# A change to a kernel

A Trainium2 kernel in Tile for eight cores. Each change is traced through the code before it is run; then its result is given, and at the end why.

## The inputs

From the reference program:

~~~python
kernel_name = 'mk_adaln_d1_jaxref_r8_b84751'
~~~

The reference program's inputs, by name, type and shape, before any split over the cores:

~~~text
L0_attn_x: bfloat16 [16, 512, 128]
L0_attn_Wq: bfloat16 [128, 128]
L0_attn_bq: bfloat16 [128]
L0_attn_Wk: bfloat16 [128, 128]
L0_attn_bk: bfloat16 [128]
L0_attn_Wv: bfloat16 [128, 128]
L0_attn_bv: bfloat16 [128]
L0_attn_Wo: bfloat16 [128, 128]
L0_attn_bo: bfloat16 [128]
L0_attn_orf: bfloat16 [32, 8]
L0_ffn_gate_W: bfloat16 [128, 8]
L0_ffn_gate_b: bfloat16 [8]
L0_ffn_W1: bfloat16 [8, 128, 512]
L0_ffn_b1: bfloat16 [8, 512]
L0_ffn_W2: bfloat16 [8, 512, 128]
L0_ffn_b2: bfloat16 [8, 128]
L0_c: bfloat16 [16, 128]
L0_wmod: bfloat16 [128, 768]
~~~

## The kernel

This version passes the check below.

~~~python
import numpy as np
import ml_dtypes
from concourse import mybir
BF = mybir.dt.bfloat16
F32 = mybir.dt.float32
F16 = mybir.dt.float16
ALU = mybir.AluOpType
ACTF = mybir.ActivationFunctionType
AX = mybir.AxisListType
def input_shard_spec():
    m = ("core_a", "core_b", "hbm")
    return {"L0_attn_x": (m, None, None), "L0_c": (m, None)}
def _const_table():
    c = np.zeros((128, 128 + 128 + 128 + 32), np.float32)
    c[:, 0:128] = np.eye(128)
    k = np.arange(128)
    c[:, 128:256] = (k[:, None] < k[None, :])
    hd = (k // 8) % 4
    hm = k // 32
    c[:, 256:384] = hd[:, None] == hm[None, :]
    dd = np.arange(32) // 8
    c[:, 384:416] = hm[:, None] == dd[None, :]
    return c.astype(ml_dtypes.bfloat16)
def kernel(tc, ins, outs):
    nc = tc.nc
    V, S, G, T = nc.vector, nc.scalar, nc.gpsimd, nc.tensor
    out = outs[0]
    S8 = float(8.0 ** -0.25)
    x_d = ins["L0_attn_x"]
    import contextlib
    with contextlib.ExitStack() as st:
        cst = st.enter_context(tc.tile_pool(name="cst", bufs=1))
        wk = st.enter_context(tc.tile_pool(name="wk", bufs=2))
        ps = st.enter_context(tc.psum_pool(name="ps", bufs=4))
        psf = st.enter_context(tc.psum_pool(name="psf", bufs=2))
        x_sb = cst.tile([128, 2, 4, 128], BF, name="x_sb")
        ct = cst.tile([128, 416], BF, name="ct")
        ctab = nc.inline_tensor(_const_table(), name="consts")
        rows = cst.tile([5, 128], BF, name="rows")
        wmod = cst.tile([128, 768], BF, name="wmod")
        wraw = cst.tile([128, 4, 128], BF, name="wraw")
        orf = cst.tile([32, 8], BF, name="orf")
        bo_r = cst.tile([1, 128], BF, name="bo_r")
        gw = cst.tile([128, 8], BF, name="gw")
        gb_r = cst.tile([1, 8], BF, name="gb_r")
        w1 = cst.tile([128, 8, 512], BF, name="w1")
        w2 = cst.tile([128, 8, 4, 128], BF, name="w2")
        b1 = cst.tile([4, 8, 128], BF, name="b1")
        b2 = cst.tile([1, 1024], BF, name="b2")
        nc.sync.dma_start(out=x_sb[:, 0], in_=x_d[0].rearrange("(p t) d -> p t d", p=128))
        G.dma_start(out=ct[:], in_=ctab[:, :])
        S.dma_start(out=rows[3:5, :], in_=ins["L0_c"][:, :])
        nc.sync.dma_start(out=wmod[:], in_=ins["L0_wmod"][:, :])
        for i, n in enumerate("qkv"):
            nc.sync.dma_start(out=wraw[:, i], in_=ins[f"L0_attn_W{n}"][:, :])
            G.dma_start(out=rows[i:i + 1, :], in_=ins[f"L0_attn_b{n}"][:].rearrange("(o d) -> o d", o=1))
        nc.sync.dma_start(out=orf[:], in_=ins["L0_attn_orf"][:, :])
        nc.sync.dma_start(out=wraw[:, 3], in_=ins["L0_attn_Wo"][:, :])
        nc.sync.dma_start(out=x_sb[:, 1], in_=x_d[1].rearrange("(p t) d -> p t d", p=128))
        G.dma_start(out=bo_r[:], in_=ins["L0_attn_bo"][:].rearrange("(o d) -> o d", o=1))
        G.dma_start(out=gw[:], in_=ins["L0_ffn_gate_W"][:, :])
        G.dma_start(out=gb_r[:], in_=ins["L0_ffn_gate_b"][:].rearrange("(o d) -> o d", o=1))
        nc.sync.dma_start(out=w1[:], in_=ins["L0_ffn_W1"][:, :, :].rearrange("e d f -> d e f"))
        for e in range(0, 8, 4):
            nc.sync.dma_start(out=w2[:, e:e + 4].rearrange("p e c d -> p (e c) d"),
                              in_=ins["L0_ffn_W2"][e:e + 4].rearrange("e (c f) d -> f (e c) d", f=128))
        G.dma_start(out=b1[:], in_=ins["L0_ffn_b1"][:, :].rearrange("e (c f) -> c e f", c=4))
        G.dma_start(out=b2[:], in_=ins["L0_ffn_b2"][:, :].rearrange("(o e) d -> o (e d)", o=1))
        ident = ct[:, 0:128]
        upper = ct[:, 128:256]
        mask = ct[:, 256:384]
        maskT = ct[:, 384:416]
        ones = cst.tile([128, 128], BF, name="ones")
        V.memset(ones[:], 1.0)
        ones16 = cst.tile([128, 128], F16, name="ones16")
        V.memset(ones16[:], 1.0)
        epsl = cst.tile([128, 1], F32, name="epsl")
        V.memset(epsl[:], 1e-5)
        epsc = cst.tile([128, 128], BF, name="epsc")
        V.memset(epsc[:], 1e-6)
        iota = cst.tile([128, 1024], F16, name="iota")
        G.iota(iota[:], pattern=[[1, 1024]], base=0, channel_multiplier=0, allow_small_or_imprecise_dtypes=True)
        slotid = cst.tile([128, 8], F32, name="slotid")
        G.iota(slotid[:], pattern=[[128, 8]], base=0, channel_multiplier=1, allow_small_or_imprecise_dtypes=True)
        e128 = cst.tile([128, 4, 8], F32, name="e128")
        G.iota(e128[:], pattern=[[0, 4], [128, 8]], base=0, channel_multiplier=0, allow_small_or_imprecise_dtypes=True)
        desc = cst.tile([128, 4, 8], F32, name="desc")
        G.iota(desc[:], pattern=[[0, 4], [-1, 8]], base=8, channel_multiplier=0, allow_small_or_imprecise_dtypes=True)
        sel4 = cst.tile([4, 512], BF, name="sel4")
        G.memset(sel4[:], 1.0)
        G.affine_select(out=sel4[:], in_=sel4[:], compare_op=ALU.is_ge, fill=0.0, base=0, pattern=[[1, 512]], channel_multiplier=-128)
        G.affine_select(out=sel4[:], in_=sel4[:], compare_op=ALU.is_ge, fill=0.0, base=127, pattern=[[-1, 512]], channel_multiplier=128)
        identf = cst.tile([128, 128], F32, name="identf")
        V.tensor_copy(identf[:], ident)
        negh = cst.tile([128, 128], BF, name="negh")
        V.tensor_scalar(negh[:], mask, -0.5, None, ALU.mult)
        pt = ps.tile([128, 5], BF, name="mm", tag="mm")
        T.transpose(pt[:], rows[:], ident[0:5, 0:5])
        colv = cst.tile([128, 5], F32, name="colv")
        V.tensor_copy(colv[:], pt[:])
        th = cst.tile([128, 2], F32, name="th")
        S.activation(th[:], colv[:, 3:5], ACTF.Tanh, scale=0.5)
        sg = cst.tile([128, 2], F32, name="sg")
        V.tensor_scalar(sg[:], th[:], 0.5, 0.5, ALU.mult, ALU.add)
        sc = cst.tile([128, 2], BF, name="sc")
        V.tensor_tensor(sc[:], sg[:], colv[:, 3:5], ALU.mult)
        scb = cst.tile([128, 2, 128], BF, name="scb")
        V.tensor_copy(scb[:], sc[:, :, None].to_broadcast([128, 2, 128]))
        pm = ps.tile([128, 6, 2], F32, name="mm", tag="mm")
        for j in (0, 1, 3, 4):
            T.matmul(pm[:, j, :], lhsT=wmod[:, j * 128:(j + 1) * 128], rhs=sc[:], start=(j == 0), stop=True, skip_group_check=True)
        mod = cst.tile([128, 6, 2], F32, name="mod")
        for j in (0, 3):
            V.tensor_copy(mod[:, j], pm[:, j])
            V.tensor_scalar(mod[:, j + 1], pm[:, j + 1], 1.0, None, ALU.add)
        pg = ps.tile([128, 2, 2, 128], F32, name="mm", tag="mm")
        for b in range(2):
            for i, j in enumerate((2, 5)):
                T.matmul(pg[:, b, i, :], lhsT=scb[:, b, :], rhs=wmod[:, j * 128:(j + 1) * 128], start=True, stop=True)
        gsign = cst.tile([128, 2, 2, 128], F32, name="gsign")
        V.tensor_scalar(gsign[:], pg[:], 0.0, 2.0, ALU.is_ge, ALU.mult)
        gabs = cst.tile([128, 2, 2, 128], F32, name="gabs")
        S.activation(gabs[:], pg[:], ACTF.Abs)
        V.tensor_scalar(gabs[:], gabs[:], 0.25, None, ALU.max)
        gB = cst.tile([128, 2, 2, 128], F32, name="gB")
        V.scalar_tensor_tensor(gB[:], gsign[:], -1.0, gabs[:], ALU.add, ALU.mult)
        pw = ps.tile([128, 4, 128], BF, name="mm", tag="mm")
        for i in range(4):
            T.transpose(pw[:, i, :], wraw[:, i, :], ident)
        wT = cst.tile([128, 4, 128], BF, name="wT")
        S.copy(wT[:], pw[:])
        bqk = cst.tile([128, 2], F32, name="bqk")
        V.tensor_scalar(bqk[:], colv[:, 0:2], S8, None, ALU.mult)
        orep = cst.tile([32, 16, 8], BF, name="orep")
        V.tensor_copy(orep[:], orf[:, None, :].to_broadcast([32, 16, 8]))
        irep = cst.tile([32, 4, 32], BF, name="irep")
        V.tensor_copy(irep[:], ct[0:32, None, 0:32].to_broadcast([32, 4, 32]))
        po = ps.tile([128, 128], F32, name="mm", tag="mm")
        T.matmul(po[:], lhsT=orep[:].rearrange("p a b -> p (a b)"), rhs=irep[:].rearrange("p a b -> p (a b)"), start=True, stop=True)
        orfbd = cst.tile([128, 128], BF, name="orfbd")
        V.tensor_tensor(orfbd[:], po[:], mask, ALU.mult)
        wo = cst.tile([128, 2, 128], BF, name="wo")
        gabo = cst.tile([128, 2, 128], F32, name="gabo")
        bvb = cst.tile([128, 128], BF, name="bvb")
        V.tensor_copy(bvb[:], colv[:, 2:3].to_broadcast([128, 128]))
        pb = ps.tile([128, 128], F32, name="mm", tag="mm")
        T.matmul(pb[:], lhsT=bvb[:], rhs=wT[:, 3, :], start=True, stop=False)
        T.matmul(pb[:], lhsT=ones[0:1, :], rhs=bo_r[:], start=False, stop=True)
        for b in range(2):
            V.tensor_tensor(wo[:, b], wT[:, 3], gB[:, b, 0], ALU.mult)
            V.tensor_tensor(gabo[:, b], pb[:], gB[:, b, 0], ALU.mult)
        gwm = cst.tile([128, 2, 8], F32, name="gwm")
        gwf = cst.tile([128, 8], F32, name="gwf")
        V.tensor_copy(gwf[:], gw[:])
        sbb = cst.tile([128, 2, 128], F32, name="sbb")
        gbf = cst.tile([1, 8], F32, name="gbf")
        V.tensor_copy(gbf[:], gb_r[:])
        onesf = cst.tile([1, 128], F32, name="onesf")
        V.memset(onesf[:], 1.0)
        gbias = cst.tile([128, 2, 8], F32, name="gbias")
        for b in range(2):
            V.tensor_scalar(gwm[:, b], gw[:], mod[:, 4, b:b + 1], None, ALU.mult)
            V.tensor_copy(sbb[:, b], mod[:, 3, b:b + 1].to_broadcast([128, 128]))
            pgb = ps.tile([128, 8], F32, name="mm", tag="mm")
            T.matmul(pgb[:], lhsT=sbb[:, b], rhs=gwf[:], start=True, stop=False)
            T.matmul(pgb[:], lhsT=onesf[:], rhs=gbf[:], start=False, stop=True)
            V.tensor_copy(gbias[:, b], pgb[:])
        def layernorm(src, dst, b, nm):
            stt = wk.tile([128, 4, 6], F32, name=f"st{nm}")
            mv = wk.tile([128, 4, 2], F32, name=f"mv{nm}")
            rstd = wk.tile([128, 4], F32, name=f"rs{nm}")
            for t in range(4):
                V.bn_stats(stt[:, t], src[:, t])
            for t in range(4):
                V.bn_aggr(mv[:, t], stt[:, t])
            S.activation(rstd[:], mv[:, :, 1], ACTF.Ln, bias=epsl[:, 0:1])
            S.activation(rstd[:], rstd[:], ACTF.Exp, scale=-0.5)
            for t in range(4):
                V.tensor_scalar(dst[:, t], src[:, t], mv[:, t, 0:1], rstd[:, t:t + 1], ALU.subtract, ALU.mult)
        def attention(b):
            hn = wk.tile([128, 4, 128], BF, name="hn")
            layernorm(x_sb[:, b], hn, b, "a")
            ph = ps.tile([128, 512], BF, name="mm", tag="mm")
            for t in range(4):
                T.transpose(ph[:, t * 128:(t + 1) * 128], hn[:, t, :], ident)
            hT = wk.tile([128, 512], BF, name="hT")
            S.activation(hT[:], ph[:], ACTF.Identity, bias=mod[:, 0, b:b + 1], scale=mod[:, 1, b:b + 1])
            ys = []
            for i in range(2):
                pq = ps.tile([128, 512], F32, name="mm", tag="mm")
                T.matmul(pq[:], lhsT=wT[:, i, :], rhs=hT[:], start=True, stop=True)
                y = wk.tile([128, 2, 512], BF, name=f"y{i}")
                S.activation(y[:, 0], pq[:], ACTF.Identity, bias=bqk[:, i:i + 1], scale=S8)
                V.tensor_tensor(y[:, 1], y[:, 0], y[:, 0], ALU.mult)
                ys.append(y)
            pv = ps.tile([128, 4, 128], F32, name="mm", tag="mm")
            for t in range(4):
                T.matmul(pv[:, t], lhsT=hT[:, t * 128:(t + 1) * 128], rhs=wT[:, 2, :], start=True, stop=True)
            vx = wk.tile([128, 4, 4, 33], BF, name="vx")
            G.memset(vx[:, :, :, 32:33], 1.0)
            V.tensor_copy(vx[:, :, :, 0:32], pv[:].rearrange("p t (g d) -> p t g d", g=4))
            y = ys[1]
            kf = wk.tile([128, 4, 4, 128], BF, name="kf")
            fp = [psf.tile([128, 2, 4, 128], F32, name="feat", tag="feat") for _ in range(2)]
            for t in range(4):
                for which, w in ((0, orfbd), (1, negh)):
                    for g in range(4):
                        r = slice(32 * g, 32 * g + 32)
                        T.matmul(fp[g // 2][:, g % 2, t, :], lhsT=y[r, which, t * 128:(t + 1) * 128], rhs=w[r, :],
                                 start=(which == 0), stop=(which == 1))
            for i in range(2):
                S.activation(kf[:, 2 * i:2 * i + 2], fp[i][:], ACTF.Exp)
            pkv = ps.tile([128, 4, 33], F32, name="mm", tag="mm")
            for t in range(4):
                T.matmul(pkv[:].rearrange("p g d -> p (g d)"), lhsT=epsc[:], rhs=vx[:, t].rearrange("p g d -> p (g d)"),
                         start=(t == 0), stop=False, skip_group_check=True)
            for g in range(4):
                for t in range(4):
                    T.matmul(pkv[:, g], lhsT=kf[:, g, t, :], rhs=vx[:, t, g], start=False, stop=(g == 3 and t == 3), skip_group_check=True)
            nw = wk.tile([128, 4, 32], BF, name="nw")
            dw = wk.tile([128, 4, 32], BF, name="dw")
            mb = maskT[:, None, :].to_broadcast([128, 4, 32])
            V.tensor_tensor(nw[:], pkv[:, :, 0:32], mb, ALU.mult)
            V.tensor_tensor(dw[:], pkv[:, :, 32:33].to_broadcast([128, 4, 32]), mb, ALU.mult)
            y = ys[0]
            qf = wk.tile([128, 4, 512], BF, name="qf")
            fp = [psf.tile([128, 2, 512], F32, name="feat", tag="feat") for _ in range(2)]
            for which, w in ((0, orfbd), (1, negh)):
                for g in range(4):
                    r = slice(32 * g, 32 * g + 32)
                    T.matmul(fp[g // 2][:, g % 2, :], lhsT=w[r, :], rhs=y[r, which, :], start=(which == 0), stop=(which == 1))
            for i in range(2):
                S.activation(qf[:, 2 * i:2 * i + 2], fp[i][:], ACTF.Exp)
                V.tensor_scalar(qf[:, 2 * i:2 * i + 2], qf[:, 2 * i:2 * i + 2], 1e-6, None, ALU.add)
            pn = ps.tile([128, 512], F32, name="mm", tag="mm")
            pd = ps.tile([128, 512], F32, name="mm", tag="mm")
            for wgt, pp in ((nw, pn), (dw, pd)):
                for g in range(4):
                    T.matmul(pp[32 * g:32 * g + 32, :], lhsT=wgt[:, g, :], rhs=qf[:, g, :], start=True, stop=True)
            rd = wk.tile([128, 512], F32, name="rd")
            V.reciprocal(rd[:], pd[:])
            aT = wk.tile([128, 512], BF, name="aT")
            V.tensor_tensor(aT[:], pn[:], rd[:], ALU.mult)
            xb = wk.tile([128, 4, 128], F32, name="xb")
            G.tensor_tensor(xb[:], x_sb[:, b], gabo[:, b][:, None, :].to_broadcast([128, 4, 128]), ALU.add)
            px = ps.tile([128, 4, 128], F32, name="mm", tag="mm")
            for t in range(4):
                T.matmul(px[:, t], lhsT=aT[:, t * 128:(t + 1) * 128], rhs=wo[:, b, :], start=True, stop=True)
            x1 = wk.tile([128, 4, 128], F32, name="x1")
            V.tensor_tensor(x1[:], px[:], xb[:], ALU.add)
            return x1
        def route(b, x1):
            h2 = wk.tile([128, 4, 128], F32, name="h2")
            layernorm(x1, h2, b, "b")
            h2b = wk.tile([128, 4, 128], BF, name="h2b")
            G.tensor_copy(h2b[:], h2[:])
            pt_ = ps.tile([128, 512], F32, name="mm", tag="mm")
            for t in range(4):
                T.transpose(pt_[:, t * 128:(t + 1) * 128], h2[:, t, :], identf[:])
            h2T = wk.tile([128, 512], F32, name="h2T")
            S.copy(h2T[:], pt_[:])
            pl = ps.tile([128, 4, 8], F32, name="mm", tag="mm")
            for t in range(4):
                T.matmul(pl[:, t], lhsT=h2T[:, t * 128:(t + 1) * 128], rhs=gwm[:, b], start=True, stop=True)
            lg = wk.tile([128, 4, 8], F32, name="lg")
            V.tensor_tensor(lg[:], pl[:], gbias[:, b][:, None, :].to_broadcast([128, 4, 8]), ALU.add)
            mx = wk.tile([128, 4], F32, name="mx")
            V.tensor_reduce(mx[:], lg[:], AX.X, ALU.max)
            eq = wk.tile([128, 4, 8], F32, name="eq")
            V.tensor_tensor(eq[:], lg[:], mx[:, :, None].to_broadcast([128, 4, 8]), ALU.is_ge)
            V.tensor_tensor(eq[:], eq[:], desc[:], ALU.mult)
            V.tensor_reduce(mx[:], eq[:], AX.X, ALU.max)
            oh = wk.tile([128, 4, 8], BF, name="oh")
            V.tensor_tensor(oh[:], eq[:], mx[:, :, None].to_broadcast([128, 4, 8]), ALU.is_equal)
            pp = ps.tile([128, 4, 8], F32, name="mm", tag="mm")
            T.matmul(pp[:].rearrange("p t e -> p (t e)"), lhsT=upper, rhs=oh[:].rearrange("p t e -> p (t e)"), start=True, stop=False, skip_group_check=True)
            for j in range(1, 4):
                T.matmul(pp[:, j:4].rearrange("p t e -> p (t e)"), lhsT=ones[:], rhs=oh[:, 0:4 - j].rearrange("p t e -> p (t e)"),
                         start=False, stop=(j == 3), skip_group_check=True)
            pe = wk.tile([128, 4, 8], F32, name="pe")
            V.tensor_tensor(pe[:], pp[:], e128[:], ALU.add)
            V.tensor_tensor(pe[:], pe[:], oh[:], ALU.mult)
            pos = wk.tile([128, 4], F32, name="pos")
            V.tensor_reduce(pos[:], pe[:], AX.X, ALU.add)
            P = wk.tile([128, 4, 1024], BF, name="P")
            for t in range(4):
                V.tensor_scalar(P[:, t], iota[:], pos[:, t:t + 1], None, ALU.is_equal)
            dg = wk.tile([128, 4, 128], F16, name="dg")
            for t in range(4):
                V.tensor_scalar(dg[:, t], ident, pos[:, t:t + 1], None, ALU.mult)
            ppb = ps.tile([128, 512], F32, name="mm", tag="mm")
            T.matmul(ppb[:], lhsT=ones16[:], rhs=dg[:].rearrange("p t k -> p (t k)"), start=True, stop=True)
            posb = wk.tile([128, 512], F16, name="posb")
            S.copy(posb[:], ppb[:])
            PT = wk.tile([128, 8, 512], BF, name="PT")
            for e in range(8):
                V.tensor_scalar(PT[:, e], posb[:], slotid[:, e:e + 1], None, ALU.is_equal)
            return h2b, P, PT
        def moe(b, x1, h2b, P, PT):
            xs = wk.tile([128, 2, 512], BF, name="xs")
            for hf in range(2):
                pxs = ps.tile([128, 512], F32, name="mm", tag="mm")
                for t in range(4):
                    T.matmul(pxs[:], lhsT=h2b[:, t], rhs=P[:, t, hf * 512:(hf + 1) * 512], start=(t == 0), stop=(t == 3))
                V.tensor_scalar(xs[:, hf], pxs[:], mod[:, 4, b:b + 1], mod[:, 3, b:b + 1], ALU.mult, ALU.add)
            ysb = wk.tile([128, 8, 128], BF, name="ysb")
            for hf in range(2):
                gT = wk.tile([128, 4, 4, 128], BF, name="gT")
                hp = [psf.tile([128, 2, 4, 128], F32, name="feat", tag="feat") for _ in range(2)]
                for q in range(4):
                    e = hf * 4 + q
                    T.matmul(hp[q // 2][:, q % 2].rearrange("p c s -> p (c s)"), lhsT=b1[:, e, :], rhs=sel4[:], start=True, stop=False, skip_group_check=True)
                for q in range(4):
                    e = hf * 4 + q
                    for c in range(4):
                        T.matmul(hp[q // 2][:, q % 2, c], lhsT=w1[:, e, c * 128:(c + 1) * 128], rhs=xs[:, hf, q * 128:(q + 1) * 128],
                                 start=False, stop=(c == 3), skip_group_check=True)
                for i in range(2):
                    S.activation(gT[:, 2 * i:2 * i + 2], hp[i][:], ACTF.Gelu)
                py = ps.tile([128, 4, 128], F32, name="mm", tag="mm")
                T.matmul(py[:].rearrange("p q d -> p (q d)"), lhsT=ones[0:1, :], rhs=b2[:, hf * 512:(hf + 1) * 512], start=True, stop=False, skip_group_check=True)
                for q in range(4):
                    e = hf * 4 + q
                    for c in range(4):
                        T.matmul(py[:, q], lhsT=gT[:, q, c, :], rhs=w2[:, e, c, :], start=False, stop=(q == 3 and c == 3), skip_group_check=True)
                V.tensor_tensor(ysb[:, hf * 4:hf * 4 + 4], py[:], gB[:, b, 1][:, None, :].to_broadcast([128, 4, 128]), ALU.mult)
            pc = ps.tile([128, 4, 128], F32, name="mm", tag="mm")
            for t in range(4):
                for e in range(8):
                    T.matmul(pc[:, t], lhsT=PT[:, e, t * 128:(t + 1) * 128], rhs=ysb[:, e, :], start=(e == 0), stop=(e == 7))
            ost = wk.tile([128, 4, 128], BF, name="ost")
            V.tensor_tensor(ost[:], pc[:], x1[:], ALU.add)
            return ost
        x1s = [attention(b) for b in range(2)]
        rts = [route(b, x1s[b]) for b in range(2)]
        for b in range(2):
            ost = moe(b, x1s[b], *rts[b])
            every = cst.tile([128, 8, 512], BF, name=f"every{b}")
            with tc.collective(replica_groups=[list(range(8))], shared_outs=[every[:]], sems=1) as cc:
                (recv,) = cc.sems
                inc = cc.remote_dma_broadcast_einops(every[:], ost[:].rearrange("p t d -> p (t d)"), remote_sem=recv, repeat="R p f -> S p R f")
                cc.wait_inc(recv, 16, acquire=[every[:]])
            nc.sync.dma_start(out=out.rearrange("(r b) (p t) d -> b p r (t d)", b=2, p=128)[b], in_=every[:])
~~~

## The check

Each version is built for the chip and then run in the instruction-level simulator with its race detector on. The run must end, and the outputs must be finite and agree with the reference within bounds. A version can fail by a data race, a semaphore race, a deadlock, NaN or inf, wrong values, a read of memory that it has not written, or a refusal by the build. The simulator fills memory that was never written with NaN and refuses most reads of bytes that still belong to an earlier tile. Tile gives a tile its slot at its first write; tiles of one tag take their slots in the order in which the code first writes them, while other ready work may be reordered; a deadlock over slots is found when the kernel is built.

## Change 1, to the kernel above

~~~diff
--- before.py
+++ after.py
@@ -10,8 +10,9 @@
 def input_shard_spec():
     m = ("core_a", "core_b", "hbm")
     return {"L0_attn_x": (m, None, None), "L0_c": (m, None)}
+NCT = 1152
 def _const_table():
-    c = np.zeros((128, 128 + 128 + 128 + 32), np.float32)
+    c = np.zeros((128, NCT), np.float32)
     c[:, 0:128] = np.eye(128)
     k = np.arange(128)
     c[:, 128:256] = (k[:, None] < k[None, :])
@@ -20,6 +21,12 @@
     c[:, 256:384] = hd[:, None] == hm[None, :]
     dd = np.arange(32) // 8
     c[:, 384:416] = hm[:, None] == dd[None, :]
+    c[:, 416:544] = -0.5 * c[:, 256:384]
+    c[0:4, 544:1056] = np.kron(np.eye(4), np.ones((1, 128)))
+    e = np.arange(32) % 8
+    c[:, 1056:1088] = 128 * e
+    c[:, 1088:1120] = 128 * (e + 1)
+    c[:, 1120:1152] = 8 - e
     return c.astype(ml_dtypes.bfloat16)
 def kernel(tc, ins, outs):
     nc = tc.nc
@@ -34,138 +41,73 @@
         ps = st.enter_context(tc.psum_pool(name="ps", bufs=4))
         psf = st.enter_context(tc.psum_pool(name="psf", bufs=2))
         x_sb = cst.tile([128, 2, 4, 128], BF, name="x_sb")
-        ct = cst.tile([128, 416], BF, name="ct")
+        ct = cst.tile([128, NCT], BF, name="ct")
         ctab = nc.inline_tensor(_const_table(), name="consts")
-        rows = cst.tile([5, 128], BF, name="rows")
+        crow = cst.tile([2, 128], BF, name="crow")
+        rows = cst.tile([4, 128], BF, name="rows")
         wmod = cst.tile([128, 768], BF, name="wmod")
         wraw = cst.tile([128, 4, 128], BF, name="wraw")
         orf = cst.tile([32, 8], BF, name="orf")
-        bo_r = cst.tile([1, 128], BF, name="bo_r")
         gw = cst.tile([128, 8], BF, name="gw")
         gb_r = cst.tile([1, 8], BF, name="gb_r")
         w1 = cst.tile([128, 8, 512], BF, name="w1")
         w2 = cst.tile([128, 8, 4, 128], BF, name="w2")
         b1 = cst.tile([4, 8, 128], BF, name="b1")
         b2 = cst.tile([1, 1024], BF, name="b2")
-        nc.sync.dma_start(out=x_sb[:, 0], in_=x_d[0].rearrange("(p t) d -> p t d", p=128))
-        G.dma_start(out=ct[:], in_=ctab[:, :])
-        S.dma_start(out=rows[3:5, :], in_=ins["L0_c"][:, :])
-        nc.sync.dma_start(out=wmod[:], in_=ins["L0_wmod"][:, :])
-        for i, n in enumerate("qkv"):
-            nc.sync.dma_start(out=wraw[:, i], in_=ins[f"L0_attn_W{n}"][:, :])
-            G.dma_start(out=rows[i:i + 1, :], in_=ins[f"L0_attn_b{n}"][:].rearrange("(o d) -> o d", o=1))
-        nc.sync.dma_start(out=orf[:], in_=ins["L0_attn_orf"][:, :])
-        nc.sync.dma_start(out=wraw[:, 3], in_=ins["L0_attn_Wo"][:, :])
-        nc.sync.dma_start(out=x_sb[:, 1], in_=x_d[1].rearrange("(p t) d -> p t d", p=128))
-        G.dma_start(out=bo_r[:], in_=ins["L0_attn_bo"][:].rearrange("(o d) -> o d", o=1))
+        def row(n):
+            return ins[n][:].rearrange("(o d) -> o d", o=1)
+        Y = nc.sync
+        S.dma_start(out=ct[:], in_=ctab[:, :])
+        S.dma_start(out=wmod[:], in_=ins["L0_wmod"][:, :])
+        S.preload_act_table_set("natural_log_exp_and_others")
+        Y.dma_start(out=x_sb[:, 0], in_=x_d[0].rearrange("(p t) d -> p t d", p=128))
+        Y.dma_start(out=crow[:], in_=ins["L0_c"][:, :])
+        Y.dma_start(out=wraw[:, 1], in_=ins["L0_attn_Wk"][:, :])
+        Y.dma_start(out=wraw[:, 0], in_=ins["L0_attn_Wq"][:, :])
+        Y.dma_start(out=wraw[:, 2], in_=ins["L0_attn_Wv"][:, :])
+        Y.dma_start(out=x_sb[:, 1], in_=x_d[1].rearrange("(p t) d -> p t d", p=128))
+        Y.dma_start(out=wraw[:, 3], in_=ins["L0_attn_Wo"][:, :])
+        G.dma_start(out=rows[0:1, :], in_=row("L0_attn_bk"))
+        G.dma_start(out=rows[1:2, :], in_=row("L0_attn_bq"))
+        G.dma_start(out=rows[2:3, :], in_=row("L0_attn_bv"))
+        G.dma_start(out=rows[3:4, :], in_=row("L0_attn_bo"))
+        G.dma_start(out=orf[:], in_=ins["L0_attn_orf"][:, :])
         G.dma_start(out=gw[:], in_=ins["L0_ffn_gate_W"][:, :])
-        G.dma_start(out=gb_r[:], in_=ins["L0_ffn_gate_b"][:].rearrange("(o d) -> o d", o=1))
-        nc.sync.dma_start(out=w1[:], in_=ins["L0_ffn_W1"][:, :, :].rearrange("e d f -> d e f"))
-        for e in range(0, 8, 4):
-            nc.sync.dma_start(out=w2[:, e:e + 4].rearrange("p e c d -> p (e c) d"),
-                              in_=ins["L0_ffn_W2"][e:e + 4].rearrange("e (c f) d -> f (e c) d", f=128))
+        G.dma_start(out=gb_r[:], in_=row("L0_ffn_gate_b"))
         G.dma_start(out=b1[:], in_=ins["L0_ffn_b1"][:, :].rearrange("e (c f) -> c e f", c=4))
         G.dma_start(out=b2[:], in_=ins["L0_ffn_b2"][:, :].rearrange("(o e) d -> o (e d)", o=1))
+        Y.dma_start(out=w1[:], in_=ins["L0_ffn_W1"][:, :, :].rearrange("e d f -> d e f"))
+        for e in range(0, 8, 4):
+            Y.dma_start(out=w2[:, e:e + 4].rearrange("p e c d -> p (e c) d"),
+                        in_=ins["L0_ffn_W2"][e:e + 4].rearrange("e (c f) d -> f (e c) d", f=128))
         ident = ct[:, 0:128]
         upper = ct[:, 128:256]
         mask = ct[:, 256:384]
         maskT = ct[:, 384:416]
+        negh = ct[:, 416:544]
+        sel4 = ct[0:4, 544:1056]
+        e128r = ct[0:1, 1056:1088]
+        lim = ct[:, 1088:1120]
+        desc = ct[:, 1120:1152].rearrange("p (t e) -> p t e", t=4)
         ones = cst.tile([128, 128], BF, name="ones")
         V.memset(ones[:], 1.0)
-        ones16 = cst.tile([128, 128], F16, name="ones16")
-        V.memset(ones16[:], 1.0)
         epsl = cst.tile([128, 1], F32, name="epsl")
         V.memset(epsl[:], 1e-5)
         epsc = cst.tile([128, 128], BF, name="epsc")
         V.memset(epsc[:], 1e-6)
+        onesf = cst.tile([128, 128], F32, name="onesf")
+        V.memset(onesf[:], 1.0 / 128)
+        onerow = cst.tile([1, 128], F32, name="onerow")
+        V.memset(onerow[:], 1.0)
         iota = cst.tile([128, 1024], F16, name="iota")
         G.iota(iota[:], pattern=[[1, 1024]], base=0, channel_multiplier=0, allow_small_or_imprecise_dtypes=True)
         slotid = cst.tile([128, 8], F32, name="slotid")
         G.iota(slotid[:], pattern=[[128, 8]], base=0, channel_multiplier=1, allow_small_or_imprecise_dtypes=True)
-        e128 = cst.tile([128, 4, 8], F32, name="e128")
-        G.iota(e128[:], pattern=[[0, 4], [128, 8]], base=0, channel_multiplier=0, allow_small_or_imprecise_dtypes=True)
-        desc = cst.tile([128, 4, 8], F32, name="desc")
-        G.iota(desc[:], pattern=[[0, 4], [-1, 8]], base=8, channel_multiplier=0, allow_small_or_imprecise_dtypes=True)
-        sel4 = cst.tile([4, 512], BF, name="sel4")
-        G.memset(sel4[:], 1.0)
-        G.affine_select(out=sel4[:], in_=sel4[:], compare_op=ALU.is_ge, fill=0.0, base=0, pattern=[[1, 512]], channel_multiplier=-128)
-        G.affine_select(out=sel4[:], in_=sel4[:], compare_op=ALU.is_ge, fill=0.0, base=127, pattern=[[-1, 512]], channel_multiplier=128)
+        id16 = cst.tile([128, 128], F16, name="id16")
+        G.tensor_copy(id16[:], ident)
         identf = cst.tile([128, 128], F32, name="identf")
-        V.tensor_copy(identf[:], ident)
-        negh = cst.tile([128, 128], BF, name="negh")
-        V.tensor_scalar(negh[:], mask, -0.5, None, ALU.mult)
-        pt = ps.tile([128, 5], BF, name="mm", tag="mm")
-        T.transpose(pt[:], rows[:], ident[0:5, 0:5])
-        colv = cst.tile([128, 5], F32, name="colv")
-        V.tensor_copy(colv[:], pt[:])
-        th = cst.tile([128, 2], F32, name="th")
-        S.activation(th[:], colv[:, 3:5], ACTF.Tanh, scale=0.5)
-        sg = cst.tile([128, 2], F32, name="sg")
-        V.tensor_scalar(sg[:], th[:], 0.5, 0.5, ALU.mult, ALU.add)
-        sc = cst.tile([128, 2], BF, name="sc")
-        V.tensor_tensor(sc[:], sg[:], colv[:, 3:5], ALU.mult)
-        scb = cst.tile([128, 2, 128], BF, name="scb")
-        V.tensor_copy(scb[:], sc[:, :, None].to_broadcast([128, 2, 128]))
-        pm = ps.tile([128, 6, 2], F32, name="mm", tag="mm")
-        for j in (0, 1, 3, 4):
-            T.matmul(pm[:, j, :], lhsT=wmod[:, j * 128:(j + 1) * 128], rhs=sc[:], start=(j == 0), stop=True, skip_group_check=True)
-        mod = cst.tile([128, 6, 2], F32, name="mod")
-        for j in (0, 3):
-            V.tensor_copy(mod[:, j], pm[:, j])
-            V.tensor_scalar(mod[:, j + 1], pm[:, j + 1], 1.0, None, ALU.add)
-        pg = ps.tile([128, 2, 2, 128], F32, name="mm", tag="mm")
-        for b in range(2):
-            for i, j in enumerate((2, 5)):
-                T.matmul(pg[:, b, i, :], lhsT=scb[:, b, :], rhs=wmod[:, j * 128:(j + 1) * 128], start=True, stop=True)
-        gsign = cst.tile([128, 2, 2, 128], F32, name="gsign")
-        V.tensor_scalar(gsign[:], pg[:], 0.0, 2.0, ALU.is_ge, ALU.mult)
-        gabs = cst.tile([128, 2, 2, 128], F32, name="gabs")
-        S.activation(gabs[:], pg[:], ACTF.Abs)
-        V.tensor_scalar(gabs[:], gabs[:], 0.25, None, ALU.max)
-        gB = cst.tile([128, 2, 2, 128], F32, name="gB")
-        V.scalar_tensor_tensor(gB[:], gsign[:], -1.0, gabs[:], ALU.add, ALU.mult)
-        pw = ps.tile([128, 4, 128], BF, name="mm", tag="mm")
-        for i in range(4):
-            T.transpose(pw[:, i, :], wraw[:, i, :], ident)
-        wT = cst.tile([128, 4, 128], BF, name="wT")
-        S.copy(wT[:], pw[:])
-        bqk = cst.tile([128, 2], F32, name="bqk")
-        V.tensor_scalar(bqk[:], colv[:, 0:2], S8, None, ALU.mult)
-        orep = cst.tile([32, 16, 8], BF, name="orep")
-        V.tensor_copy(orep[:], orf[:, None, :].to_broadcast([32, 16, 8]))
-        irep = cst.tile([32, 4, 32], BF, name="irep")
-        V.tensor_copy(irep[:], ct[0:32, None, 0:32].to_broadcast([32, 4, 32]))
-        po = ps.tile([128, 128], F32, name="mm", tag="mm")
-        T.matmul(po[:], lhsT=orep[:].rearrange("p a b -> p (a b)"), rhs=irep[:].rearrange("p a b -> p (a b)"), start=True, stop=True)
-        orfbd = cst.tile([128, 128], BF, name="orfbd")
-        V.tensor_tensor(orfbd[:], po[:], mask, ALU.mult)
-        wo = cst.tile([128, 2, 128], BF, name="wo")
-        gabo = cst.tile([128, 2, 128], F32, name="gabo")
-        bvb = cst.tile([128, 128], BF, name="bvb")
-        V.tensor_copy(bvb[:], colv[:, 2:3].to_broadcast([128, 128]))
-        pb = ps.tile([128, 128], F32, name="mm", tag="mm")
-        T.matmul(pb[:], lhsT=bvb[:], rhs=wT[:, 3, :], start=True, stop=False)
-        T.matmul(pb[:], lhsT=ones[0:1, :], rhs=bo_r[:], start=False, stop=True)
-        for b in range(2):
-            V.tensor_tensor(wo[:, b], wT[:, 3], gB[:, b, 0], ALU.mult)
-            V.tensor_tensor(gabo[:, b], pb[:], gB[:, b, 0], ALU.mult)
-        gwm = cst.tile([128, 2, 8], F32, name="gwm")
-        gwf = cst.tile([128, 8], F32, name="gwf")
-        V.tensor_copy(gwf[:], gw[:])
-        sbb = cst.tile([128, 2, 128], F32, name="sbb")
-        gbf = cst.tile([1, 8], F32, name="gbf")
-        V.tensor_copy(gbf[:], gb_r[:])
-        onesf = cst.tile([1, 128], F32, name="onesf")
-        V.memset(onesf[:], 1.0)
-        gbias = cst.tile([128, 2, 8], F32, name="gbias")
-        for b in range(2):
-            V.tensor_scalar(gwm[:, b], gw[:], mod[:, 4, b:b + 1], None, ALU.mult)
-            V.tensor_copy(sbb[:, b], mod[:, 3, b:b + 1].to_broadcast([128, 128]))
-            pgb = ps.tile([128, 8], F32, name="mm", tag="mm")
-            T.matmul(pgb[:], lhsT=sbb[:, b], rhs=gwf[:], start=True, stop=False)
-            T.matmul(pgb[:], lhsT=onesf[:], rhs=gbf[:], start=False, stop=True)
-            V.tensor_copy(gbias[:, b], pgb[:])
-        def layernorm(src, dst, b, nm):
+        G.tensor_copy(identf[:], ident)
+        def ln_stats(src, nm):
             stt = wk.tile([128, 4, 6], F32, name=f"st{nm}")
             mv = wk.tile([128, 4, 2], F32, name=f"mv{nm}")
             rstd = wk.tile([128, 4], F32, name=f"rs{nm}")
@@ -175,24 +117,114 @@
                 V.bn_aggr(mv[:, t], stt[:, t])
             S.activation(rstd[:], mv[:, :, 1], ACTF.Ln, bias=epsl[:, 0:1])
             S.activation(rstd[:], rstd[:], ACTF.Exp, scale=-0.5)
-            for t in range(4):
-                V.tensor_scalar(dst[:, t], src[:, t], mv[:, t, 0:1], rstd[:, t:t + 1], ALU.subtract, ALU.mult)
-        def attention(b):
-            hn = wk.tile([128, 4, 128], BF, name="hn")
-            layernorm(x_sb[:, b], hn, b, "a")
+            return mv, rstd
+        def ln_apply(src, dst, mv, rstd, eng):
+            for t in range(4):
+                eng.tensor_scalar(dst[:, t], src[:, t], mv[:, t, 0:1], rstd[:, t:t + 1], ALU.subtract, ALU.mult)
+        pt = ps.tile([128, 2], BF, name="mm", tag="mm")
+        T.transpose(pt[:], crow[:], ident[0:2, 0:2])
+        ccol = cst.tile([128, 2], F32, name="ccol")
+        V.tensor_copy(ccol[:], pt[:])
+        cm = cst.tile([128, 2], F32, name="cm")
+        V.tensor_scalar(cm[:], ccol[:], -80.0, None, ALU.max)
+        em = cst.tile([128, 2], F32, name="em")
+        S.activation(em[:], cm[:], ACTF.Exp, scale=-1.0)
+        V.tensor_scalar(em[:], em[:], 1.0, None, ALU.add)
+        V.reciprocal(em[:], em[:])
+        sc = cst.tile([128, 2], BF, name="sc")
+        V.tensor_tensor(sc[:], em[:], ccol[:], ALU.mult)
+        pm = ps.tile([128, 6, 2], F32, name="mm", tag="mm")
+        for j in range(6):
+            T.matmul(pm[:, j, :], lhsT=wmod[:, j * 128:(j + 1) * 128], rhs=sc[:], start=(j == 0), stop=True, skip_group_check=True)
+        mod = cst.tile([128, 6, 2], F32, name="mod")
+        V.tensor_copy(mod[:], pm[:])
+        mod1 = cst.tile([128, 2, 2], F32, name="mod1")
+        V.tensor_scalar(mod1[:], pm[:, 1::3], 1.0, None, ALU.add)
+        mvr = [ln_stats(x_sb[:, 0], "a")]
+        hn0 = wk.tile([128, 4, 128], BF, name="hn")
+        ln_apply(x_sb[:, 0], hn0, *mvr[0], V)
+        pw = ps.tile([128, 3, 128], BF, name="mm", tag="mm")
+        for i in (1, 0, 2):
+            T.transpose(pw[:, i, :], wraw[:, i, :], ident)
+        wT = cst.tile([128, 3, 128], BF, name="wT")
+        S.copy(wT[:], pw[:])
+        pt2 = ps.tile([128, 4], BF, name="mm", tag="mm")
+        T.transpose(pt2[:], rows[:], ident[0:4, 0:4])
+        colv = cst.tile([128, 4], F32, name="colv")
+        V.tensor_copy(colv[:], pt2[:])
+        bqk = cst.tile([128, 2], F32, name="bqk")
+        V.tensor_scalar(bqk[:], colv[:, 0:2], S8, None, ALU.mult)
+        po = ps.tile([128, 128], F32, name="mm", tag="mm")
+        orep = cst.tile([32, 16, 8], BF, name="orep")
+        G.tensor_copy(orep[:], orf[:, None, :].to_broadcast([32, 16, 8]))
+        T.matmul(po[:], lhsT=orep[:].rearrange("p a b -> p (a b)"), rhs=ct[0:32, None, 0:32].to_broadcast([32, 4, 32]), start=True, stop=True)
+        orfbd = cst.tile([128, 128], BF, name="orfbd")
+        V.tensor_tensor(orfbd[:], po[:], mask, ALU.mult)
+        mvr.append(ln_stats(x_sb[:, 1], "a"))
+        hn1 = wk.tile([128, 4, 128], BF, name="hn")
+        ln_apply(x_sb[:, 1], hn1, *mvr[1], G)
+        wo = cst.tile([128, 2, 128], BF, name="wo")
+        gabo = cst.tile([128, 2, 128], F32, name="gabo")
+        gbB = cst.tile([128, 2, 128], F32, name="gbB")
+        gwm = cst.tile([128, 2, 8], F32, name="gwm")
+        gbias = cst.tile([128, 2, 8], F32, name="gbias")
+        def late_prep():
+            gs = cst.tile([128, 2, 2], F32, name="gs")
+            V.tensor_scalar(gs[:], mod[:, 2::3], 0.0, 2.0, ALU.is_ge, ALU.mult)
+            gabs = cst.tile([128, 2, 2], F32, name="gabs")
+            V.scalar_tensor_tensor(gabs[:], mod[:, 2::3], -1.0, mod[:, 2::3], ALU.mult, ALU.max)
+            V.tensor_scalar(gabs[:], gabs[:], 0.25, None, ALU.max)
+            gcl = cst.tile([128, 2, 2], F32, name="gcl")
+            V.scalar_tensor_tensor(gcl[:], gs[:], -1.0, gabs[:], ALU.add, ALU.mult)
+            boga = cst.tile([128, 2], F32, name="boga")
+            V.tensor_scalar(boga[:], gcl[:, 0], colv[:, 3:4], None, ALU.mult)
+            wsc = cst.tile([128, 2, 128], BF, name="wsc")
+            dgo = cst.tile([128, 2, 2, 128], BF, name="dgo")
+            pwo = ps.tile([128, 2, 128], BF, name="mm", tag="mm")
+            for b in range(2):
+                V.tensor_scalar(wsc[:, b], wraw[:, 3], gcl[:, 0, b:b + 1], None, ALU.mult)
+                V.tensor_scalar(dgo[:, 0, b], ident, boga[:, b:b + 1], None, ALU.mult)
+                V.tensor_scalar(dgo[:, 1, b], ident, gcl[:, 1, b:b + 1], None, ALU.mult)
+                T.transpose(pwo[:, b], wsc[:, b], ident)
+            S.copy(wo[:], pwo[:])
+            bvb = cst.tile([128, 128], BF, name="bvb")
+            V.tensor_copy(bvb[:], colv[:, 2:3].to_broadcast([128, 128]))
+            pb = ps.tile([128, 2, 2, 128], F32, name="mm", tag="mm")
+            T.matmul(pb[:, 0].rearrange("p b d -> p (b d)"), lhsT=bvb[:], rhs=wo[:].rearrange("p b d -> p (b d)"), start=True, stop=False, skip_group_check=True)
+            T.matmul(pb[:].rearrange("p i b d -> p (i b d)"), lhsT=ones[:], rhs=dgo[:].rearrange("p i b d -> p (i b d)"), start=False, stop=True, skip_group_check=True)
+            V.tensor_copy(gabo[:], pb[:, 0])
+            S.copy(gbB[:], pb[:, 1])
+        def gate_prep():
+            gwf = cst.tile([128, 8], F32, name="gwf")
+            G.tensor_copy(gwf[:], gw[:])
+            gbf = cst.tile([1, 8], F32, name="gbf")
+            G.tensor_copy(gbf[:], gb_r[:])
+            gwu = cst.tile([128, 2, 8], F32, name="gwu")
+            sbb = cst.tile([128, 2, 128], F32, name="sbb")
+            pgb = ps.tile([128, 3, 2, 8], F32, name="mm", tag="mm")
+            for b in range(2):
+                V.tensor_scalar(gwu[:, b], gwf[:], mod1[:, 1, b:b + 1], None, ALU.mult)
+                G.tensor_copy(sbb[:, b], mod[:, 3, b:b + 1].to_broadcast([128, 128]))
+            T.matmul(pgb[:, 0].rearrange("p b e -> p (b e)"), lhsT=onesf[:], rhs=gwu[:].rearrange("p b e -> p (b e)"), start=True, stop=True, skip_group_check=True)
+            for b in range(2):
+                T.matmul(pgb[:, 1, b], lhsT=sbb[:, b], rhs=gwf[:], start=False, stop=False, skip_group_check=True)
+                T.matmul(pgb[:, 1, b], lhsT=onerow[:], rhs=gbf[:], start=False, stop=True, skip_group_check=True)
+            V.tensor_tensor(gwm[:], gwu[:], pgb[:, 0], ALU.subtract)
+            V.tensor_copy(gbias[:], pgb[:, 1])
+        def attention(b, hn):
             ph = ps.tile([128, 512], BF, name="mm", tag="mm")
             for t in range(4):
                 T.transpose(ph[:, t * 128:(t + 1) * 128], hn[:, t, :], ident)
             hT = wk.tile([128, 512], BF, name="hT")
-            S.activation(hT[:], ph[:], ACTF.Identity, bias=mod[:, 0, b:b + 1], scale=mod[:, 1, b:b + 1])
-            ys = []
-            for i in range(2):
+            S.activation(hT[:], ph[:], ACTF.Identity, bias=mod[:, 0, b:b + 1], scale=mod1[:, 0, b:b + 1])
+            ys = [None, None]
+            for i in (1, 0):
                 pq = ps.tile([128, 512], F32, name="mm", tag="mm")
                 T.matmul(pq[:], lhsT=wT[:, i, :], rhs=hT[:], start=True, stop=True)
                 y = wk.tile([128, 2, 512], BF, name=f"y{i}")
-                S.activation(y[:, 0], pq[:], ACTF.Identity, bias=bqk[:, i:i + 1], scale=S8)
-                V.tensor_tensor(y[:, 1], y[:, 0], y[:, 0], ALU.mult)
-                ys.append(y)
+                S.activation(y[:, 0], pq[:], ACTF.Identity, bias=bqk[:, 1 - i:2 - i], scale=S8)
+                (V if i else G).tensor_tensor(y[:, 1], y[:, 0], y[:, 0], ALU.mult)
+                ys[i] = y
             pv = ps.tile([128, 4, 128], F32, name="mm", tag="mm")
             for t in range(4):
                 T.matmul(pv[:, t], lhsT=hT[:, t * 128:(t + 1) * 128], rhs=wT[:, 2, :], start=True, stop=True)
@@ -220,8 +252,8 @@
             nw = wk.tile([128, 4, 32], BF, name="nw")
             dw = wk.tile([128, 4, 32], BF, name="dw")
             mb = maskT[:, None, :].to_broadcast([128, 4, 32])
+            V.tensor_tensor(dw[:], pkv[:, :, 32:33].to_broadcast([128, 4, 32]), mb, ALU.mult)
             V.tensor_tensor(nw[:], pkv[:, :, 0:32], mb, ALU.mult)
-            V.tensor_tensor(dw[:], pkv[:, :, 32:33].to_broadcast([128, 4, 32]), mb, ALU.mult)
             y = ys[0]
             qf = wk.tile([128, 4, 512], BF, name="qf")
             fp = [psf.tile([128, 2, 512], F32, name="feat", tag="feat") for _ in range(2)]
@@ -231,16 +263,22 @@
                     T.matmul(fp[g // 2][:, g % 2, :], lhsT=w[r, :], rhs=y[r, which, :], start=(which == 0), stop=(which == 1))
             for i in range(2):
                 S.activation(qf[:, 2 * i:2 * i + 2], fp[i][:], ACTF.Exp)
-                V.tensor_scalar(qf[:, 2 * i:2 * i + 2], qf[:, 2 * i:2 * i + 2], 1e-6, None, ALU.add)
+            pe_ = ps.tile([128, 2], F32, name="mm", tag="mm")
+            for i, wgt in enumerate((nw, dw)):
+                for g in range(4):
+                    T.matmul(pe_[32 * g:32 * g + 32, i:i + 1], lhsT=wgt[:, g, :], rhs=epsc[:, 0:1], start=True, stop=True, skip_group_check=True)
+            ec = wk.tile([128, 2], F32, name="ec")
+            V.tensor_copy(ec[:], pe_[:])
             pn = ps.tile([128, 512], F32, name="mm", tag="mm")
             pd = ps.tile([128, 512], F32, name="mm", tag="mm")
-            for wgt, pp in ((nw, pn), (dw, pd)):
+            for wgt, pp in ((dw, pd), (nw, pn)):
                 for g in range(4):
                     T.matmul(pp[32 * g:32 * g + 32, :], lhsT=wgt[:, g, :], rhs=qf[:, g, :], start=True, stop=True)
             rd = wk.tile([128, 512], F32, name="rd")
-            V.reciprocal(rd[:], pd[:])
+            S.activation(rd[:], pd[:], ACTF.Ln, bias=ec[:, 1:2])
+            S.activation(rd[:], rd[:], ACTF.Exp, scale=-1.0)
             aT = wk.tile([128, 512], BF, name="aT")
-            V.tensor_tensor(aT[:], pn[:], rd[:], ALU.mult)
+            V.scalar_tensor_tensor(aT[:], pn[:], ec[:, 0:1], rd[:], ALU.add, ALU.mult)
             xb = wk.tile([128, 4, 128], F32, name="xb")
             G.tensor_tensor(xb[:], x_sb[:, b], gabo[:, b][:, None, :].to_broadcast([128, 4, 128]), ALU.add)
             px = ps.tile([128, 4, 128], F32, name="mm", tag="mm")
@@ -250,51 +288,53 @@
             V.tensor_tensor(x1[:], px[:], xb[:], ALU.add)
             return x1
         def route(b, x1):
-            h2 = wk.tile([128, 4, 128], F32, name="h2")
-            layernorm(x1, h2, b, "b")
-            h2b = wk.tile([128, 4, 128], BF, name="h2b")
-            G.tensor_copy(h2b[:], h2[:])
             pt_ = ps.tile([128, 512], F32, name="mm", tag="mm")
             for t in range(4):
-                T.transpose(pt_[:, t * 128:(t + 1) * 128], h2[:, t, :], identf[:])
-            h2T = wk.tile([128, 512], F32, name="h2T")
-            S.copy(h2T[:], pt_[:])
+                T.transpose(pt_[:, t * 128:(t + 1) * 128], x1[:, t, :], identf[:])
+            x1T = wk.tile([128, 512], F32, name="x1T")
+            S.copy(x1T[:], pt_[:])
+            mv, rstd = ln_stats(x1, "b")
             pl = ps.tile([128, 4, 8], F32, name="mm", tag="mm")
             for t in range(4):
-                T.matmul(pl[:, t], lhsT=h2T[:, t * 128:(t + 1) * 128], rhs=gwm[:, b], start=True, stop=True)
+                T.matmul(pl[:, t], lhsT=x1T[:, t * 128:(t + 1) * 128], rhs=gwm[:, b], start=True, stop=True)
             lg = wk.tile([128, 4, 8], F32, name="lg")
-            V.tensor_tensor(lg[:], pl[:], gbias[:, b][:, None, :].to_broadcast([128, 4, 8]), ALU.add)
+            V.tensor_tensor(lg[:], pl[:], rstd[:, :, None].to_broadcast([128, 4, 8]), ALU.mult)
+            V.tensor_tensor(lg[:], lg[:], gbias[:, b][:, None, :].to_broadcast([128, 4, 8]), ALU.add)
             mx = wk.tile([128, 4], F32, name="mx")
             V.tensor_reduce(mx[:], lg[:], AX.X, ALU.max)
             eq = wk.tile([128, 4, 8], F32, name="eq")
             V.tensor_tensor(eq[:], lg[:], mx[:, :, None].to_broadcast([128, 4, 8]), ALU.is_ge)
-            V.tensor_tensor(eq[:], eq[:], desc[:], ALU.mult)
+            V.tensor_tensor(eq[:], eq[:], desc, ALU.mult)
             V.tensor_reduce(mx[:], eq[:], AX.X, ALU.max)
             oh = wk.tile([128, 4, 8], BF, name="oh")
             V.tensor_tensor(oh[:], eq[:], mx[:, :, None].to_broadcast([128, 4, 8]), ALU.is_equal)
+            h2b = wk.tile([128, 4, 128], BF, name="h2b")
+            ln_apply(x1, h2b, mv, rstd, V)
             pp = ps.tile([128, 4, 8], F32, name="mm", tag="mm")
-            T.matmul(pp[:].rearrange("p t e -> p (t e)"), lhsT=upper, rhs=oh[:].rearrange("p t e -> p (t e)"), start=True, stop=False, skip_group_check=True)
+            T.matmul(pp[:].rearrange("p t e -> p (t e)"), lhsT=ones[0:1, :], rhs=e128r, start=True, stop=False, skip_group_check=True)
+            T.matmul(pp[:].rearrange("p t e -> p (t e)"), lhsT=upper, rhs=oh[:].rearrange("p t e -> p (t e)"), start=False, stop=False, skip_group_check=True)
             for j in range(1, 4):
                 T.matmul(pp[:, j:4].rearrange("p t e -> p (t e)"), lhsT=ones[:], rhs=oh[:, 0:4 - j].rearrange("p t e -> p (t e)"),
                          start=False, stop=(j == 3), skip_group_check=True)
-            pe = wk.tile([128, 4, 8], F32, name="pe")
-            V.tensor_tensor(pe[:], pp[:], e128[:], ALU.add)
-            V.tensor_tensor(pe[:], pe[:], oh[:], ALU.mult)
+            ov = wk.tile([128, 4, 8], F32, name="ov")
+            V.tensor_tensor(ov[:], pp[:], lim.rearrange("p (t e) -> p t e", t=4), ALU.is_ge)
+            V.scalar_tensor_tensor(ov[:], ov[:], 2048.0, pp[:], ALU.mult, ALU.add)
+            V.tensor_tensor(ov[:], ov[:], oh[:], ALU.mult)
             pos = wk.tile([128, 4], F32, name="pos")
-            V.tensor_reduce(pos[:], pe[:], AX.X, ALU.add)
+            V.tensor_reduce(pos[:], ov[:], AX.X, ALU.add)
             P = wk.tile([128, 4, 1024], BF, name="P")
             for t in range(4):
                 V.tensor_scalar(P[:, t], iota[:], pos[:, t:t + 1], None, ALU.is_equal)
-            dg = wk.tile([128, 4, 128], F16, name="dg")
-            for t in range(4):
-                V.tensor_scalar(dg[:, t], ident, pos[:, t:t + 1], None, ALU.mult)
+            pos16 = wk.tile([128, 4], F16, name="pos16")
+            G.tensor_copy(pos16[:], pos[:])
             ppb = ps.tile([128, 512], F32, name="mm", tag="mm")
-            T.matmul(ppb[:], lhsT=ones16[:], rhs=dg[:].rearrange("p t k -> p (t k)"), start=True, stop=True)
+            for t in range(4):
+                T.matmul(ppb[:, t * 128:(t + 1) * 128], lhsT=pos16[:, t:t + 1].to_broadcast([128, 128]), rhs=id16[:], start=True, stop=True)
             posb = wk.tile([128, 512], F16, name="posb")
             S.copy(posb[:], ppb[:])
             PT = wk.tile([128, 8, 512], BF, name="PT")
             for e in range(8):
-                V.tensor_scalar(PT[:, e], posb[:], slotid[:, e:e + 1], None, ALU.is_equal)
+                (G if e in (6, 7) else V).tensor_scalar(PT[:, e], posb[:], slotid[:, e:e + 1], None, ALU.is_equal)
             return h2b, P, PT
         def moe(b, x1, h2b, P, PT):
             xs = wk.tile([128, 2, 512], BF, name="xs")
@@ -302,14 +342,14 @@
                 pxs = ps.tile([128, 512], F32, name="mm", tag="mm")
                 for t in range(4):
                     T.matmul(pxs[:], lhsT=h2b[:, t], rhs=P[:, t, hf * 512:(hf + 1) * 512], start=(t == 0), stop=(t == 3))
-                V.tensor_scalar(xs[:, hf], pxs[:], mod[:, 4, b:b + 1], mod[:, 3, b:b + 1], ALU.mult, ALU.add)
+                V.tensor_scalar(xs[:, hf], pxs[:], mod1[:, 1, b:b + 1], mod[:, 3, b:b + 1], ALU.mult, ALU.add)
             ysb = wk.tile([128, 8, 128], BF, name="ysb")
             for hf in range(2):
                 gT = wk.tile([128, 4, 4, 128], BF, name="gT")
                 hp = [psf.tile([128, 2, 4, 128], F32, name="feat", tag="feat") for _ in range(2)]
                 for q in range(4):
                     e = hf * 4 + q
-                    T.matmul(hp[q // 2][:, q % 2].rearrange("p c s -> p (c s)"), lhsT=b1[:, e, :], rhs=sel4[:], start=True, stop=False, skip_group_check=True)
+                    T.matmul(hp[q // 2][:, q % 2].rearrange("p c s -> p (c s)"), lhsT=b1[:, e, :], rhs=sel4, start=True, stop=False, skip_group_check=True)
                 for q in range(4):
                     e = hf * 4 + q
                     for c in range(4):
@@ -323,7 +363,7 @@
                     e = hf * 4 + q
                     for c in range(4):
                         T.matmul(py[:, q], lhsT=gT[:, q, c, :], rhs=w2[:, e, c, :], start=False, stop=(q == 3 and c == 3), skip_group_check=True)
-                V.tensor_tensor(ysb[:, hf * 4:hf * 4 + 4], py[:], gB[:, b, 1][:, None, :].to_broadcast([128, 4, 128]), ALU.mult)
+                V.tensor_tensor(ysb[:, hf * 4:hf * 4 + 4], py[:], gbB[:, b][:, None, :].to_broadcast([128, 4, 128]), ALU.mult)
             pc = ps.tile([128, 4, 128], F32, name="mm", tag="mm")
             for t in range(4):
                 for e in range(8):
@@ -331,8 +371,13 @@
             ost = wk.tile([128, 4, 128], BF, name="ost")
             V.tensor_tensor(ost[:], pc[:], x1[:], ALU.add)
             return ost
-        x1s = [attention(b) for b in range(2)]
-        rts = [route(b, x1s[b]) for b in range(2)]
+        x1a = attention(0, hn0)
+        late_prep()
+        gate_prep()
+        x1s = [x1a]
+        rts = [route(0, x1a)]
+        x1s.append(attention(1, hn1))
+        rts.append(route(1, x1s[1]))
         for b in range(2):
             ost = moe(b, x1s[b], *rts[b])
             every = cst.tile([128, 8, 512], BF, name=f"every{b}")
~~~

### Trace

1. The diff in order, no judgement yet.
- `NCT = 1152`: constant table `ct` grows from 416 to 1152 bf16 columns (832 to 2304 bytes a partition) and holds `negh`, `sel4`, `e128r`, `lim`, `desc`.
- Loads: `rows` becomes [4,128] in order k, q, v, o; `crow` [2,128] is new; issue queues change; `preload_act_table_set` is added.
- `layernorm` is split into `ln_stats` and `ln_apply`; SiLU goes through Exp; `mod`/`mod1` replace the old `mod`; `wT` keeps three matrices.
- `wo`, `gabo`, `gbB`, `gwm`, `gbias` are tiles whose writes move into `late_prep()` and `gate_prep()`.
- Attention: `hn` becomes an argument, k comes before q, `pe_`/`ec` carry the epsilon, and Ln/Exp gives the reciprocal.
- Route: raw `x1` transposed, centred `gwm`, overflow test against `lim`, `pos16` broadcast matmul.
- Bottom: `attention(0, hn0)`, then `late_prep()`, `gate_prep()`, then route 0, attention 1, route 1.

2. Constants. Is every slice written? `sel4` is rows 0:4, columns 544:1056, from `np.kron(np.eye(4), np.ones((1,128)))`, shape 4 by 512. `lim` reaches 128*8 = 1024, and `128*e` reaches 896; both are exact in bf16. `c[:, 416:544] = -0.5 * c[:, 256:384]` comes after the mask is filled. The single DMA `S.dma_start(out=ct[:], ...)` writes all 1152 columns before any use.

3. Row order. `rows[0:1]` is bk and `rows[1:2]` is bq. In attention, i=1 (k) uses `bqk[:, 1 - i:2 - i]` = column 0 = bk; i=0 uses column 1 = bq. `wT[:, 1]` is Wk by the load into `wraw[:, 1]`. These agree. The four-row transpose uses `ident[0:4, 0:4]`, which matches.

4. Modulation. Does `pm` keep all six columns? j=0 has `start=True` and clears the bank's written bits; j=1..5 have `start=False` on disjoint columns whose bits are clear, so they overwrite, as the Trainium skill's PSUM page describes. `mod1[:, 0]` is 1+mod[1] and `mod1[:, 1]` is 1+mod[4] by `pm[:, 1::3]`. `cm` is at least -80, so Exp of at most 80 stays finite in fp32.

5. Tags before attention. Two `hn` tiles and two sets of `sta`, `mva`, `rsa` are alive with `bufs=2`; both fit. The ps pool has four one-bank slots, and psf has two slots of 4096 bytes, two banks each; 4 + 4 = 8 banks. `pt`, `pm`, `pw`, `pt2`, `po` are each copied out soon after.

6. The moved writes: who writes `wo` and `gabo` before attention reads them? In the old version, before any call, the loop ran `V.tensor_tensor(wo[:, b], wT[:, 3], gB[:, b, 0], ALU.mult)` and `V.tensor_tensor(gabo[:, b], pb[:], gB[:, b, 0], ALU.mult)`. Both are removed. The only writers now are `S.copy(wo[:], pwo[:])` and `V.tensor_copy(gabo[:], pb[:, 0])`, both inside `late_prep()`.

7. Run the bottom of the kernel by hand. `x1a = attention(0, hn0)` is traced first. Near its end, with b=0, it issues `G.tensor_tensor(xb[:], x_sb[:, b], gabo[:, b][:, None, :]..., ALU.add)`, reading 128 fp32 values a partition. Then for t=0, 1, 2 and 3 it issues the `px[:, t]` matmul with `rhs=wo[:, b, :]`. At that point `late_prep` has only been defined. `late_prep()` is called on the next line.

8. Could something reverse the order? Could `late_prep` be reached inside `attention`? The attention lines, changed or kept, contain no such call, and the name is new in this diff. Could the scheduler move the writes ahead? Dependencies follow traced order: a write after a read is a WAR edge, so `S.copy(wo[:], ...)` is ordered behind the px matmuls, not ahead of them. Tile gives a slot at the first write, and here a read precedes the first write. For b=0 the bytes of both tiles are therefore unwritten at the read.

9. Consequence. The read of `gabo[:, 0]` and `wo[:, 0]` either has no bytes behind it or reads NaN-filled memory. For b=1, `attention(1, hn1)` follows `late_prep()`, so its reads are covered. `gwm` and `gbias` are read in `route(0, x1a)`, after `gate_prep()`, and `gbB` only in `moe`; those closures come in time.

10. Remaining places, briefly. `pe_`: each quadrant writes column 0 and then column 1 with `start=True`; the second clears bits, not data, so column 0 survives for `V.tensor_copy(ec[:], pe_[:])`. `pn`/`pd`: `pd` is now written first, and slots follow first writes; two of four are held. The addition of `ec` equals the former `+1e-6` on `qf`, folded through linearity.

11. `pgb`: the first matmul starts the bank, and plane 1 uses `start=False` on clear bits, overwriting and then adding `onerow` times `gbf`. `pb` is 2*2*128 = 512 fp32, exactly one bank; the first matmul covers columns 0:256, the second adds there and overwrites 256:512. Correct.

12. Route overflow: a position past its limit gains 2048, so `pos` is at least 2176. fp16 rounds above 2048 to even values, but none falls below 1024, so neither `iota` nor `slotid` matches. GpSimd touches only SBUF operands in the added lines (`orf`, `mod`, `y`, `posb` and others), so no PSUM access by it appears.

13. Weighing. The read of `gabo` and `wo` ahead of their only writers is certain on every schedule, because it lies in the traced order. NaN would only be its consequence, and a build-time objection would be to the same unwritten read. The forecast is that the first failure will be a read of memory that was never written.

Verdict before the run: it reads memory that it has not written, or goes out of bounds (chance of passing: 3 in 100).

### Result

The version read memory that it had not written, or went out of bounds.

~~~text
concourse.bass_interp.WorkerFailure: Worker process crashed during simulation: 1 (exit code 1), 2 (exit code 1), 3 (exit code 1), 4 (exit code 1), 5 (exit code 1), 6 (exit code 1), 7 (exit code 1), 8 (exit code 1)
Worker 1 raised RuntimeError: Attempt to read data for sbuf tensor gabo_237 (id: 48) accessed memory that's uninitialized
(The other workers' errors are in this exception's `raised`, and on stderr.)
~~~

## Trying a fix

Step 7 found this fault: worker 1's gabo_237 (id: 48) is the `gabo` that `attention(0, hn0)` reads for `xb`. `wo` has the same slip. Both need their writes before that read; calling `late_prep()` inside attention just before `xb` supplies them and keeps the preparation late.

~~~diff
--- before.py
+++ after.py
@@ -280,4 +280,6 @@
             aT = wk.tile([128, 512], BF, name="aT")
             V.scalar_tensor_tensor(aT[:], pn[:], ec[:, 0:1], rd[:], ALU.add, ALU.mult)
+            if b == 0:
+                late_prep()
             xb = wk.tile([128, 4, 128], F32, name="xb")
             G.tensor_tensor(xb[:], x_sb[:, b], gabo[:, b][:, None, :].to_broadcast([128, 4, 128]), ALU.add)
@@ -373,5 +375,4 @@
             return ost
         x1a = attention(0, hn0)
-        late_prep()
         gate_prep()
         x1s = [x1a]
~~~

With b = 0 the copies into `gabo` and `wo` now precede both reads, and b = 1 reuses the results. The new order places `pwo` and `pb` ahead of `px` in the four-slot ps pool; `pn` and `pd` are freed by reads that wait for neither, so no slot cycle follows. SBUF totals stay the same. The remaining risk is a fault in the later route or moe code that the first one hid; none was found. Chance of passing: 87 in 100.

The patched version passed the check.

The run confirms that `late_prep()`, called inside attention before `xb`, ends the uninitialized read and that nothing later fails the check; the patched version was not run on a chip. This cures the fault: the added order is the true dependency of `xb` and `px` on their operands. Given up is running batch 0's tail ahead of the preparation, which was never legal. By the code, calling `late_prep()` before `attention(0, hn0)` would also mend it; that was not run.

## Why change 1 failed

A tile's read must follow its write in traced order, because a write traced later can only be ordered after that read. This comes from how dependencies are drawn from the order of the calls. Before the change, the loop that wrote `wo[:, b]` and `gabo[:, b]` stood ahead of every attention call.

A chip would be harmed too (not run): by the code, nothing loads batch 0's gated output weights and bias before their use, so they would be whatever the memory held.

The trace in hindsight. The forecast was right. Steps 6 and 7 decided it. Step 9 named both tiles; the message shows `gabo`, and `wo` is the same fault by the code, likely next but not shown. The passing patched version places the writes of both ahead of their reads, so it does not test either alone.

Step 10's count "two of four are held" covers the pair `pd` and `pn` and leaves out `pe_`, which is written just before `pd`; the three tiles still fit in four slots. The alternatives left open in step 9, "no bytes behind it or reads NaN-filled memory", are settled by the message: an uninitialized read.

To carry over. When setup code is moved into a helper function, find for each tile it writes the first read in call order, including reads inside functions called earlier, and check that the helper's call comes before it.
